# A change to a kernel

A Trainium2 kernel in Tile for eight cores. Each change is traced through the code before it is run; then its result is given, and at the end why.

## The inputs

From the reference program:

~~~python
kernel_name = 'mk_perceiver_d1_seqx_r2_7343de'
~~~

The reference program's inputs, by name, type and shape, before any split over the cores:

~~~text
x: bfloat16 [16, 64, 512]
ctx_1024: bfloat16 [16, 1601, 512]
L0_xattn_Wq: bfloat16 [512, 512]
L0_xattn_bq: bfloat16 [512]
L0_xattn_Wkv: bfloat16 [512, 1024]
L0_xattn_bkv: bfloat16 [1024]
L0_xattn_Wout: bfloat16 [512, 512]
L0_xattn_bout: bfloat16 [512]
L0_attn_Wq: bfloat16 [512, 512]
L0_attn_Wk: bfloat16 [512, 512]
L0_attn_Wv: bfloat16 [512, 512]
L0_attn_Wo: bfloat16 [512, 512]
L0_ffn_w1: bfloat16 [8, 2048, 512]
L0_ffn_w2: bfloat16 [8, 512, 1024]
L0_ffn_router_w: bfloat16 [8, 512]
~~~

## The kernel

This version passes the check below. Parts that the changes do not touch are left out, as marked.

~~~python
import ml_dtypes
import numpy as np
import concourse.bass as bass
from concourse import mybir
BF = mybir.dt.bfloat16
F32 = mybir.dt.float32
AF = mybir.ActivationFunctionType
ALU = mybir.AluOpType
AX = mybir.AxisListType
GROUPS = [list(range(8))]
SCALE = 32 ** -0.5
LC = 1601
NJ = 13
CAP = 256
L_MIN, L_MAX = 1e-18, 1e30
I16 = mybir.dt.int16
I32 = mybir.dt.int32
def input_shard_spec():
    a = ("core_a", "core_b", "hbm")
    return {
        "x": (a, None, None),
        "ctx_1024": (a, None, None),
        "L0_ffn_w1": (a, None, None),
        "L0_ffn_w2": (a, None, None),
    }
class K:
    pass
def constants():
    p = np.arange(128)
    cols = {}
    cols["ident"] = np.eye(128)
    cols["id64"] = (p[:, None] % 64 == np.arange(64)[None, :]) * 1.0
    cols["hm"] = (p[:, None] // 32 == np.arange(4)[None, :]) * 1.0
    cols["tri"] = (p[:, None] < np.arange(128)[None, :] % 64) * 1.0
    tok = np.zeros((128, 8, 2))
    tok[:64, :, 0] = p[:64, None] + 1
    tok[:64, :, 1] = 64 * np.arange(8)[None, :]
    cols["tok"] = tok.reshape(128, 16)
    cols["selm"] = (p[:, None] % 16 == 4 * np.arange(4)[None, :] + p[:, None] // 32) * 1.0
    cols["ones"] = np.ones((128, 128))
    cols["low"] = np.ones((128, 128)) * (p[:, None] < 64)
    cols["swap"] = (p[:, None] == (np.arange(128)[None, :] + 64) % 128) * 1.0
    where, off = {}, 0
    for n, v in cols.items():
        where[n] = (off, off + v.shape[1])
        off += v.shape[1]
    return np.concatenate(list(cols.values()), axis=1).astype(ml_dtypes.bfloat16), where
def setup(tc, ins, k):
    nc = tc.nc
    w = k.w
    pid = nc.sync.partition_id()
    k.wkv = [w.tile([128, 4, 128, 2], BF, name=f"wkv{g}") for g in range(4)]
    wkvs = ins["L0_xattn_Wkv"].rearrange("(k p) c -> p k c", p=128)
    k.ctxT = []
    for b in range(2):
        row = []
        for c in range(4):
            n = 512 if c < 3 else 80
            if b == 0 and c == 0:
                row.append([k.cx.tile([128, 4, 256], BF, name=f"ctxT0_0{i}") for i in range(2)])
            else:
                row.append(k.cx.tile([128, 4, n], BF, name=f"ctxT{b}_{c}"))
        k.ctxT.append(row)
    def load_ctx(b, c):
        t0, n = (c * 512, 512) if c < 3 else (LC - 80, 80)
        nc.sync.dma_start_transpose(out=k.ctxT[b][c][:], in_=ins["ctx_1024"][b, t0 : t0 + n, :])
    def load_wkv(g):
        nc.sync.dma_start(
            out=k.wkv[g][:].rearrange("p k c two -> p k (c two)"), in_=wkvs[:, :, g * 256 : (g + 1) * 256]
        )
    k.bkvrow = w.tile([1, 512, 2], BF, name="bkvrow")
    nc.scalar.dma_start(out=k.bkvrow[:], in_=ins["L0_xattn_bkv"].rearrange("(o c two) -> o c two", o=1, two=2))
    load_wkv(0)
    for i in range(2):
        nc.sync.dma_start_transpose(out=k.ctxT[0][0][i][:], in_=ins["ctx_1024"][0, i * 256 : (i + 1) * 256, :])
    for g in range(1, 4):
        load_wkv(g)
    k.xbt = w.tile([128, 512], BF, name="xbt")
    nc.sync.dma_start(out=k.xbt[:], in_=ins["x"].rearrange("b t c -> (b t) c"))
    table, where = constants()
    cst_d = nc.inline_tensor(table, name="cst_table")
    cst = w.tile([128, table.shape[1]], BF, name="cst")
    nc.sync.dma_start(out=cst[:], in_=cst_d[:, :])
    def const(n):
        return cst[:, where[n][0] : where[n][1]]
    k.ident, k.id64, k.hm = const("ident"), const("id64"), const("hm")
    k.tri, k.ones, k.selm, k.low = const("tri"), const("ones"), const("selm"), const("low")
    k.tok = const("tok").rearrange("p (c two) -> p c two", two=2)
    k.bq = w.tile([1, 512], BF, name="bq")
    nc.sync.dma_start(out=k.bq[:], in_=ins["L0_xattn_bq"].rearrange("(o c) -> o c", o=1))
    k.wq = w.tile([128, 4, 512], BF, name="wq")
    nc.sync.dma_start(out=k.wq[:], in_=ins["L0_xattn_Wq"].rearrange("(k p) c -> p k c", p=128))
    for c in range(1, 4):
        load_ctx(0, c)
    k.x16 = w.tile([64, 2, 512], BF, name="x16")
    nc.sync.dma_start(out=k.x16[:], in_=ins["x"].rearrange("b t c -> t b c"))
    k.rw = w.tile([8, 512], BF, name="rw")
    nc.sync.dma_start(out=k.rw[:], in_=ins["L0_ffn_router_w"][:, :])
    k.bout = w.tile([1, 512], BF, name="bout")
    nc.sync.dma_start(out=k.bout[:], in_=ins["L0_xattn_bout"].rearrange("(o c) -> o c", o=1))
    k.wo = w.tile([128, 4, 512], BF, name="wout")
    nc.sync.dma_start(out=k.wo[:], in_=ins["L0_xattn_Wout"].rearrange("(k p) c -> p k c", p=128))
    eye_d = nc.inline_tensor(np.eye(8).astype(ml_dtypes.bfloat16), name="eye_table")
    k.mine8 = w.tile([128, 8], BF, name="mine8")
    nc.sync.dma_start(out=k.mine8[:], in_=eye_d[bass.ds(pid, 1), :].to_broadcast([128, 8]))
    for c in range(2):
        load_ctx(1, c)
    k.lin = {}
    for nm in ("Wk", "Wv", "Wq", "Wo"):
        t = w.tile([128, 4, 512], BF, name="lin" + nm)
        nc.sync.dma_start_transpose(out=t[:], in_=ins["L0_attn_" + nm][:, :])
        k.lin[nm] = t
    for c in range(2, 4):
        load_ctx(1, c)
    k.w1T = w.tile([128, 4, 2048], BF, name="w1T")
    for i in range(4):
        nc.sync.dma_start_transpose(
            out=k.w1T[:, :, i * 512 : (i + 1) * 512], in_=ins["L0_ffn_w1"][0, i * 512 : (i + 1) * 512, :]
        )
    k.w2T = w.tile([128, 8, 512], BF, name="w2T")
    nc.sync.dma_start_transpose(out=k.w2T[:], in_=ins["L0_ffn_w2"][0])
    k.swap = w.tile([128, 128], F32, name="swap")
    k.wv = w.tile([128, 4, 512], BF, name="wv")
    for g in range(4):
        eng = nc.gpsimd if g < 2 else nc.vector
        eng.tensor_copy(k.wv[:, :, g * 128 : (g + 1) * 128], k.wkv[g][:, :, :, 1])
    nc.gpsimd.tensor_copy(k.swap[:], const("swap"))
    k.nhalf = w.tile([128, 1], F32, name="nhalf")
    nc.gpsimd.memset(k.nhalf[:], -0.5)
    k.one = w.tile([1, 128], BF, name="one")
    nc.vector.memset(k.one[:], 1.0)
    k.scrap = w.tile([1, 1], F32, name="scrap")
    nc.scalar.activation(k.scrap[:], k.one[:, 0:1], AF.Exp)
    for b in range(2):
        nc.gpsimd.memset(k.vbig[b][:, :, 32], 1.0)
    k.slot = w.tile([128, CAP], I16, name="slot")
    nc.gpsimd.iota(k.slot[:], pattern=[[1, CAP]], base=4096, channel_multiplier=0)
    k.iota = w.tile([128, 513], I16, name="iota")
    nc.gpsimd.iota(k.iota[:], pattern=[[1, 513]], base=0, channel_multiplier=0)
def rstd(tc, k, mv, tag):
    nc = tc.nc
    ve = k.t.tile([128, 2], F32, name="ve_" + tag, tag="ve")
    nc.vector.tensor_scalar(ve[:, 0:1], mv[:, 1:2], 1e-5, None, op0=ALU.add)
    nc.gpsimd.tensor_tensor(ve[:, 1:2], ve[:, 0:1], k.nhalf[:], op=ALU.pow)
    return ve[:, 1:2]
def layernorm(tc, k, src, dst, tag, wait, rest=None):
    nc = tc.nc
    st = k.t.tile([128, 2, nc.vector.BN_STATS_DIM], F32, name="st_" + tag, tag="st")
    nc.vector.bn_stats(st[:, 0, :], src)
    yield wait
    sp = k.psM.tile([128, nc.vector.BN_STATS_DIM], F32, name="stp", tag="c")
    nc.tensor.matmul(sp[:], lhsT=k.swap[:], rhs=st[:, 0, :], start=True, stop=True)
    nc.vector.tensor_copy(st[:, 1, :], sp[:])
    mv = k.t.tile([128, nc.vector.BN_AGGR_DIM], F32, name="mv_" + tag, tag="mv")
    nc.vector.bn_aggr(mv[:], st[:])
    rs = rstd(tc, k, mv, tag)
    done = nc.vector.tensor_scalar(dst, src, mv[:, 0:1], rs, op0=ALU.subtract, op1=ALU.mult)
    if rest is not None:
        full = k.t.tile([128, 256], F32, name="full", tag="full")
        off = k.t.tile([128, 1], F32, name="off", tag="off")
        nc.vector.scalar_tensor_tensor(off[:], mv[:, 0:1], -1.0, rs, op0=ALU.mult, op1=ALU.mult)
        nc.scalar.activation(full[:], src, AF.Identity, bias=off[:, 0:1], scale=rs)
        nc.vector.tensor_tensor(rest, full[:], dst, op=ALU.subtract)
    return done
def transpose2(tc, k, src, name):
    nc = tc.nc
    tp = k.psM.tile([128, 2, 128], BF, name="tp", tag="c")
    for j in range(2):
        nc.tensor.transpose(tp[:, j, :], src[:, j * 128 : (j + 1) * 128], k.ident)
    out = k.t.tile([128, 2, 128], BF, name=name, tag="xT")
    nc.vector.tensor_copy(out[:], tp[:])
    return out
def kt_cols(xT, kt):
    return xT[:, kt % 2, 64 * (kt // 2) : 64 * (kt // 2) + 64]
def queries(tc, k):
    nc = tc.nc
    bp = k.psM.tile([128, 4], F32, name="bqp", tag="c")
    for g in range(4):
# ... lines 179 to 185 left out
    k.bqc = k.w.tile([128, 4], F32, name="bqc")
    nc.vector.tensor_copy(k.bqc[:], bp[:])
    yield
    st = k.w.tile([128, nc.vector.BN_STATS_DIM], F32, name="st_q")
    nc.vector.bn_stats(st[:], k.xbt[:])
    mv = k.t.tile([128, nc.vector.BN_AGGR_DIM], F32, name="mv_q", tag="mv")
    nc.vector.bn_aggr(mv[:], st[:])
    rs = rstd(tc, k, mv, "q")
    xn = k.t.tile([128, 512], BF, name="xn1", tag="xn")
    nc.vector.tensor_scalar(xn[:], k.xbt[:], mv[:, 0:1], rs, op0=ALU.subtract, op1=ALU.mult)
    tp = k.psM.tile([128, 4, 128], BF, name="tpq", tag="c")
    for i in range(4):
        nc.tensor.transpose(tp[:, i, :], xn[:, i * 128 : (i + 1) * 128], k.ident)
    k.xnT = k.w.tile([128, 4, 128], BF, name="xn1T")
    nc.vector.tensor_copy(k.xnT[:], tp[:])
    yield
    k.QT = k.w.tile([128, 4, 2, 64], BF, name="QT")
    qp = k.psM.tile([128, 4, 128], F32, name="qp", tag="c")
# ... lines 204 to 212 left out
    nc.vector.tensor_tensor(
        k.QT[:].rearrange("p g b t -> p g (b t)"),
        qp[:],
        k.bqc[:].unsqueeze(2).to_broadcast([128, 4, 128]),
        op=ALU.add,
    )
def key_bias(tc, k):
    nc = tc.nc
    p = k.psM.tile([128, 4], F32, name="bkp", tag="c")
# ... lines 222 to 229 left out
    k.bk32 = k.w.tile([128, 4], F32, name="bk32")
    nc.vector.tensor_copy(k.bk32[:], p[:])
def value_bias(tc, k):
    nc = tc.nc
    p = k.psM.tile([128, 512], F32, name="bvp", tag="c")
    nc.tensor.matmul(p[:], lhsT=k.one[:], rhs=k.bkvrow[:, :, 1], start=True, stop=True)
    k.bv = k.w.tile([128, 512], BF, name="bv")
    nc.scalar.activation(k.bv[:], p[:], AF.Copy)
def residual(tc, k, b, dst, stop):
    nc = tc.nc
    for i, (l, r) in enumerate(((k.ident[0:64, 0:64], k.x16[:, b, :]), (k.ones[0:1, 0:64], k.bout[:]))):
        for hh in range(2):
            nc.tensor.matmul(
                dst[64 * hh : 64 * hh + 64, :],
                lhsT=l,
                rhs=r[:, hh * 256 : (hh + 1) * 256],
                start=(i == 0),
                stop=(stop and i == 1),
                skip_group_check=True,
            )
def attention(tc, k, b, mid=lambda: None):
    nc = tc.nc
    KT, V = k.KT[b], k.V[b]
    spent = [0]
    def cost(ns):
        ns, spent[0] = ns + spent[0], 0
        return ns
    def kproj(c, gs):
        src = k.ctxT[b][c]
        for g in gs:
            p = k.psM.tile([128, 512], F32, name="kp", tag="kv")
            parts = [(p[:], src)] if type(src) is not list else [(p[:, i * 256 : (i + 1) * 256], src[i]) for i in range(2)]
            for dst, part in parts:
                for kt in range(4):
                    nc.tensor.matmul(
                        dst, lhsT=k.wkv[g][:, kt, :, 0], rhs=part[:, kt, :], start=(kt == 0), stop=(kt == 3)
                    )
                    if kt == (1 if len(parts) == 1 else 3) and part is parts[0][1]:
                        yield cost(525)
            nc.scalar.activation(
# ... lines 270 to 272 left out
    def kproj_tail():
        p = k.psM.tile([128, 4, 65], F32, name="kp", tag="kv")
# ... lines 275 to 283 left out
        nc.vector.tensor_tensor(
            KT[:, :, 1536:LC], p[:], k.bk32[:].unsqueeze(2).to_broadcast([128, 4, 65]), op=ALU.add
        )
    def vproj(jt):
        c = jt // 4
        s0, n = ((jt % 4) * 128, 128) if jt < 12 else (15, 65)
        src = k.ctxT[b][c]
        if type(src) is list:
            src, s0 = src[jt // 2], s0 % 256
        p = k.psM.tile([128, 512], F32, name="vp", tag="kv")
        for kt in range(4):
# ... lines 295 to 297 left out
            if kt == 1:
                yield cost(525)
        nc.vector.tensor_tensor(V[0:n, jt, :], p[0:n, :], k.bv[0:n, :], op=ALU.add)
    def scores(u):
        jts = [2 * u, 2 * u + 1] if u < 6 else [12]
        n = 128 if u < 6 else 65
        m = len(jts)
        S = k.psA.tile([128, 4, 2, 4, 64], F32, name="S", tag="S")
# ... lines 306 to 315 left out
        P = k.pp.tile([128, 4, 2, 4, 64], BF, name="P", tag="P")
        for a in range(m) if b == 1 else (slice(0, m),):
            nc.scalar.activation(P[0:n, :, a], S[0:n, :, a], AF.Exp, scale=SCALE)
        return P, jts, n
# ... lines 320 to 328 left out
    OL = None
    Ps, sums = [], []
    for u, (jts, c, gs) in enumerate(plan):
# ... lines 332 to 342 left out
        if u == 2:
            OL = k.psA.tile([128, 2, 4, 64], F32, name=f"O{b}", tag="O")
# ... lines 345 to 361 left out
        elif b == 0:
            a = k.pp.tile([128, 4, 4, 64], BF, name="A", tag="A", bufs=4)
            nc.vector.tensor_tensor(a[:], P[:, :, 0], P[:, :, 1], op=ALU.add)
            sums.append(a[:])
            if u % 2 == 1:
                a = k.pp.tile([128, 4, 4, 64], BF, name="A", tag="A", bufs=4)
                nc.vector.tensor_tensor(a[:], sums[-2], sums[-1], op=ALU.add)
                sums[-2:] = [a[:]]
    def last():
        P, ts, n = Ps.pop()
        for a in sums:
            denominators(k, OL, 128, a)
        denominators(k, OL, n, P[0:n, :, 0])
        pv(k, OL, V, ts[0], n, P[0:n, :, 0])
        return normalise(tc, k, OL)
    return last
def pv(k, OL, V, jt, n, P):
    for g in range(4):
        for r in range(4):
            h = 4 * g + r
            k.nc.tensor.matmul(
                OL[32 * r : 32 * r + 32, 0, g, :],
                lhsT=V[0:n, jt, 32 * h : 32 * h + 32],
                rhs=P[:, r, g, :],
                start=(jt == 0 and g == 0),
                stop=(jt == 12 and g == 3),
                skip_group_check=True,
            )
def denominators(k, OL, n, P):
    for r in range(4):
        k.nc.tensor.matmul(
            OL[32 * r : 32 * r + 32, 1].rearrange("p g q -> p (g q)"),
            lhsT=k.ones[0:n, 0:32],
            rhs=P[:, r].rearrange("p g q -> p (g q)"),
            start=False,
            stop=False,
            skip_group_check=True,
        )
def normalise(tc, k, OL):
    nc = tc.nc
    ri = k.t.tile([128, 4, 64], F32, name="ri", tag="ri")
    O = k.t.tile([128, 4, 64], F32, name="Os", tag="full")
    OT = k.t.tile([128, 2, 4, 64], BF, name="OT", tag="OT")
    for h in range(2):
        g = slice(2 * h, 2 * h + 2)
        nc.vector.reciprocal(ri[:, g], OL[:, 1, g])
        nc.vector.tensor_tensor(OT[:, 0, g], OL[:, 0, g], ri[:, g], op=ALU.mult)
    nc.vector.tensor_tensor(O[:], OL[:, 0], ri[:], op=ALU.mult)
    nc.vector.tensor_tensor(OT[:, 1], O[:], OT[:, 0], op=ALU.subtract)
    return OT, ri
def softmax_flag(tc, k, ri, dst):
    nc = tc.nc
    sums = k.t.tile([128, 2], F32, name="lsum", tag="lsum")
    scrap = k.t.tile([128, 4, 64], BF, name="lscrap", tag="lscrap")
    minus = k.t.tile([128, 1], F32, name="lminus", tag="lminus")
    nc.vector.memset(minus[:], -1.0)
    nc.scalar.activation(scrap[:], ri[:], AF.Identity, bias=minus[:, 0:1], accum_out=sums[:, 0:1])
    nc.scalar.activation(scrap[:], ri[:], AF.Sign, scale=L_MAX, bias=minus[:, 0:1], accum_out=sums[:, 1:2])
    ok = k.t.tile([128, 2], F32, name="lok", tag="lok")
    nc.vector.tensor_scalar(ok[:, 0:1], sums[:, 0:1], 1 / L_MIN, None, op0=ALU.is_lt)
    nc.vector.scalar_tensor_tensor(ok[:, 1:2], sums[:, 1:2], 255.5, ok[:, 0:1], op0=ALU.is_gt, op1=ALU.mult)
    nc.vector.tensor_scalar(dst, ok[:, 1:2], -1.0, 1.0, op0=ALU.mult, op1=ALU.add)
def featuremap(tc, k, src, dst, shape, tag, alone):
    nc = tc.nc
    mn = k.t.tile(shape, F32, name="fm_mn" + tag, tag="fm_mn" + tag)
    if alone:
        nc.scalar.activation(mn[:], src, AF.Relu, scale=-1.0)
    else:
        nc.vector.tensor_scalar(mn[:], src, 0.0, -1.0, op0=ALU.min, op1=ALU.mult)
    ex = k.t.tile(shape, F32, name="fm_ex" + tag, tag="fm_ex" + tag)
    nc.scalar.activation(ex[:], mn[:], AF.Exp, scale=-1.0)
    nc.vector.scalar_tensor_tensor(dst, src, 0.0, ex[:], op0=ALU.max, op1=ALU.add)
def run(steps):
    while True:
        try:
            next(steps)
        except StopIteration as done:
            return done.value
class Fill:
    def __init__(self, steps):
        self.steps, self.debt, self.result, self.done = steps, 0, None, False
    def take(self, ns):
        self.debt += ns
        while self.debt > 0 and not self.done:
            try:
                self.debt -= next(self.steps)
            except StopIteration as end:
                self.result, self.done = end.value, True
    def finish(self):
        self.take(1e9)
        return self.result
def weave(steps, fill, least=-1e9):
    while True:
        try:
            ns = next(steps)
            fill.debt = max(fill.debt, least)
            fill.take(ns)
        except StopIteration as done:
            return done.value
def chain(tc, k, b, OT, ri, X=None):
    nc = tc.nc
    ps = k.psM
    alone = X is not None
    t2 = "kv" if alone else "c"
    def stage(bank, lhs, rhs, first, n=4):
        for i in range(n):
            for hh in range(2):
                nc.tensor.matmul(
                    bank[64 * hh : 64 * hh + 64, :],
                    lhsT=lhs(i),
                    rhs=rhs[:, i % 4, hh * 256 : (hh + 1) * 256],
                    start=(first and i == 0),
                    stop=(i == n - 1),
                    skip_group_check=True,
                )
    if alone:
        residual(tc, k, b, X, False)
    yield 1500 if alone else 2400
    if alone:
        x1 = X
        stage(X, lambda i: OT[:, i // 4, i % 4, :], k.wo, False, 8)
    else:
        xp = ps.tile([128, 256], F32, name="xp", tag="c")
        residual(tc, k, b, xp, False)
        stage(xp, lambda i: OT[:, i // 4, i % 4, :], k.wo, False, 8)
        x1 = k.t.tile([128, 256], F32, name="x1", tag="x1")
        nc.vector.tensor_copy(x1[:], xp[:])
    xn = k.t.tile([128, 256], BF, name="xn2", tag="xn")
    yield from layernorm(tc, k, x1[:], xn[:], f"a{b}", 600 if alone else 1600)
    yield 1700 if alone else 2000
    xT = transpose2(tc, k, xn, "xn2T")
    yield 450
    kp = ps.tile([128, 256], F32, name="lkp", tag=t2)
    stage(kp, lambda i: kt_cols(xT, i), k.lin["Wk"], True)
    kf = k.t.tile([128, 256], BF, name="kf", tag="kf")
    featuremap(tc, k, kp[:], kf[:], [128, 256], "k", alone)
    if not alone:
        yield 1300
    vp = ps.tile([128, 256], F32, name="lvp", tag=t2)
    stage(vp, lambda i: kt_cols(xT, i), k.lin["Wv"], True)
    vb = k.vbig[b]
    nc.scalar.activation(vb[:, :, 0:32], vp[:].rearrange("p (h d) -> p h d", d=32), AF.Copy)
    if not alone:
        yield 800
    qp = ps.tile([128, 4, 64], F32, name="lqp", tag="c")
    for g in range(4):
        for kt in range(4):
            nc.tensor.matmul(
                qp[:, g, :],
                lhsT=k.lin["Wq"][:, kt, g * 128 : (g + 1) * 128],
                rhs=kt_cols(xT, kt),
                start=(kt == 0),
                stop=(kt == 3),
            )
    qf = k.t.tile([128, 4, 64], BF, name="qf", tag="qf")
    featuremap(tc, k, qp[:], qf[:], [128, 4, 64], "q", alone)
    yield 400 if alone else 1500
    kvbd = k.t.tile([128, 4, 4, 33], BF, name="kvbd", tag="kvbd")
    hm = k.hm.unsqueeze(1).unsqueeze(3).to_broadcast([128, 2, 4, 33])
    for hh in range(2):
        h0 = 64 * hh
        if not alone and hh == 1:
            yield 500
        kvp = ps.tile([128, 2, 4, 33], F32, name="kvp", tag=t2)
        for j in range(2):
            nc.tensor.matmul(
                kvp[:, j].rearrange("p h d -> p (h d)"),
                lhsT=kf[h0 : h0 + 64, j * 128 : (j + 1) * 128],
                rhs=vb[h0 : h0 + 64, 4 * j : 4 * j + 4, :].rearrange("p h d -> p (h d)"),
                start=True,
                stop=True,
            )
        nc.vector.tensor_tensor(kvbd[:, 2 * hh : 2 * hh + 2], kvp[:], hm, op=ALU.mult)
    yield 900
    npm = ps.tile([128, 2, 4, 33], F32, name="npm", tag=t2)
    for j in range(2):
        for hh in range(2):
            nc.tensor.matmul(
                npm[64 * hh : 64 * hh + 64, j].rearrange("p h d -> p (h d)"),
                lhsT=qf[:, 2 * hh + j, :],
                rhs=kvbd[:, 2 * hh + j].rearrange("p h d -> p (h d)"),
                start=True,
                stop=True,
            )
    rd = k.t.tile([128, 2, 4], F32, name="rd", tag="rd")
    nc.vector.tensor_scalar(rd[:], npm[:, :, :, 32], 1e-6, None, op0=ALU.add)
    nc.vector.reciprocal(rd[:], rd[:])
    at = k.t.tile([128, 256], BF, name="at", tag="at")
    normed = nc.vector.tensor_tensor(
        at[:].rearrange("p (j h d) -> p j h d", j=2, h=4),
        npm[:, :, :, 0:32],
        rd[:].unsqueeze(3).to_broadcast([128, 2, 4, 32]),
        op=ALU.mult,
    )
    pay = k.t.tile([128, 10], BF, name="pay", tag="pay")
    with tc.issue_after(normed.ins):
        softmax_flag(tc, k, ri, pay[:, 8:9])
    yield 1000 if alone else 1700
    aT = transpose2(tc, k, at, "aT")
    yield 450 if alone else 900
    if alone:
        x2 = X
        stage(X, lambda i: kt_cols(aT, i), k.lin["Wo"], False)
    else:
        op = ps.tile([128, 256], F32, name="lop", tag="c")
        stage(op, lambda i: kt_cols(aT, i), k.lin["Wo"], True)
        x2 = k.t.tile([128, 256], F32, name="x2", tag="x2")
        nc.vector.tensor_add(x2[:], op[:], x1[:])
    x3 = k.t.tile([128, 256], BF, name="x3", tag="x3")
    x3r = k.t.tile([128, 256], BF, name="x3r", tag="x3r")
# ... lines 572 to 574 left out
    else:
        nc.gpsimd.tensor_copy(k.x2l[b][:], x2[:])
    nc.gpsimd.tensor_copy(pay[:, 9:10], k.w2T[:, 7, 511:512])
    yield 2100 if alone else 2000
    tp = ps.tile([128, 2, 2, 128], BF, name="tp3", tag="c")
# ... lines 580 to 584 left out
    x3T = k.t.tile([128, 2, 2, 128], BF, name="xn3T", tag="xn3T")
# ... lines 586 to 589 left out
def allgather(tc, k, every, mine, pat):
    with tc.collective(replica_groups=GROUPS, shared_outs=[every], sems=1) as cc:
        (r,) = cc.sems
        inc = cc.remote_dma_broadcast_einops(every, mine, remote_sem=r, repeat=pat)
        cc.wait_inc(r, inc, acquire=[every])
def gather_tokens(tc, k, evx, evm, x3, pay):
    with tc.collective(replica_groups=GROUPS, shared_outs=[evx[:], evm[:]], sems=2) as cc:
        a, m = cc.sems
        pat = "R p f -> S p R f"
        inc_x = cc.remote_dma_broadcast_einops(evx[:], x3[:], remote_sem=a, repeat=pat)
        inc_m = cc.remote_dma_broadcast_einops(evm[:], pay[:], remote_sem=m, repeat=pat)
        cc.wait_inc(a, inc_x, acquire=[evx[:]])
        cc.wait_inc(m, inc_m, acquire=[evm[:]])
def alltoall(tc, k, recv, send, pat):
    with tc.collective(replica_groups=GROUPS, shared_outs=[recv], sems=1) as cc:
        (r,) = cc.sems
        inc = cc.remote_dma_broadcast_einops(recv, send, remote_sem=r, rearrange=pat)
        cc.wait_inc(r, inc, acquire=[recv])
def router(tc, k, xTs, sel):
    nc = tc.nc
    gp = k.psM.tile([128, 8], F32, name="gp", tag="c")
    for hh in range(2):
        for i, xT in enumerate(xTs):
            for kt in range(4):
                nc.tensor.matmul(
                    gp[64 * hh : 64 * hh + 64, :],
                    lhsT=kt_cols(xT, kt),
                    rhs=k.rwT[:, kt, :],
# ... lines 618 to 621 left out
    mx = k.t.tile([128, 8], F32, name="mx", tag="mx")
    nc.vector.max(mx[:], lg[:])
    nc.vector.tensor_scalar(sel, lg[:], mx[:, 1:2], None, op0=ALU.is_ge)
    sh = k.t.tile([128, 8], F32, name="sh", tag="sh")
    nc.vector.tensor_scalar(sh[:], lg[:], mx[:, 0:1], None, op0=ALU.subtract)
    ex = k.t.tile([128, 8], F32, name="rex", tag="rex")
    sm = k.t.tile([128, 1], F32, name="rsm", tag="rsm")
    nc.scalar.activation(ex[:], sh[:], AF.Exp, accum_out=sm[:])
    return sel, ex, sm
def combine_weights(tc, k, b, route):
    nc = tc.nc
    sel, ex, sm = route
    nc.vector.reciprocal(sm[:], sm[:])
    cb = k.t.tile([128, 8], F32, name="cb", tag="cb")
    nc.vector.tensor_tensor(cb[:], sel, ex[:], op=ALU.mult)
    nc.vector.tensor_scalar(cb[:], cb[:], sm[:, 0:1], 0.5, op0=ALU.mult, op1=ALU.mult)
    D = k.D[b]
    for e in range(8):
        nc.gpsimd.tensor_scalar(D[:, e, :], k.id64, cb[:, e : e + 1], None, op0=ALU.mult)
    return D
def positions(tc, k, f, ev):
    nc = tc.nc
    tmp = f.tile([128, 8, 8], BF, name="seltmp", tag="seltmp")
    nc.vector.tensor_tensor(
        tmp[:], ev[:, :, 0:8], k.mine8[:].unsqueeze(1).to_broadcast([128, 8, 8]), op=ALU.mult
    )
    mn = f.tile([128, 8], F32, name="mine", tag="mine")
    nc.vector.tensor_reduce(mn[:], tmp[:], axis=AX.X, op=ALU.add)
    mb = f.tile([128, 2, 8], BF, name="mineb", tag="mineb")
    nc.vector.tensor_copy(mb[:, 0, :], mn[:])
    inc = f.tile([128, 8], F32, name="minc", tag="minc")
    nc.vector.tensor_tensor_scan(inc[:], k.ones[:, 0:8], mn[:], 0.0, op0=ALU.mult, op1=ALU.add)
    last = nc.vector.tensor_tensor(mb[:, 1, :], inc[:], mn[:], op=ALU.subtract)
    return mn, mb, last
def slots(tc, k, f, mask, ps, tag, half=lambda ins: None):
    nc = tc.nc
    mn, mb, _ = mask
    pp = ps.tile([128, 24], F32, name="posp", tag=tag, bufs=1)
    nc.tensor.matmul(pp[:, 0:8], lhsT=k.tri, rhs=mb[:, 0, :], start=True, stop=False)
    nc.tensor.matmul(pp[:, 0:8], lhsT=k.low, rhs=mb[:, 1, :], start=False, stop=True)
    pos = f.tile([128, 8], F32, name="pos", tag="pos")
    nc.vector.scalar_tensor_tensor(pos[:], mn[:], 4096.0, pp[:, 0:8], op0=ALU.mult, op1=ALU.add)
    oh = f.tile([128, 8, CAP], BF, name="oh", tag="oh", bufs=1)
    for c in range(8):
        made = nc.vector.tensor_scalar(oh[:, c, :], k.slot[:], pos[:, c : c + 1], None, op0=ALU.is_equal)
        if c == 3:
            half(made.ins)
    return oh, made
def token_map(tc, k, f, oh, ps, tag, bufs=2):
    nc = tc.nc
    ns = CAP // 128
    tp = ps.tile([128, ns, 2], F32, name="tokp", tag=tag, bufs=bufs)
# ... lines 674 to 682 left out
    tk = f.tile([128, ns], F32, name="tk", tag="tk")
    nc.vector.tensor_reduce(tk[:], tp[:], axis=AX.X, op=ALU.add)
    oht = f.tile([128, ns, 512], BF, name="oht", tag="oht", bufs=1)
    for st in range(ns):
        nc.vector.tensor_scalar(oht[:, st, :], k.iota[:, 1:513], tk[:, st : st + 1], None, op0=ALU.is_equal)
    return oht
def general_flag(tc, k, f, b, ev, ps, tag):
    nc = tc.nc
    se = f.tile([128, 16], BF, name="flagin", tag="flagin")
    ne = f.tile([128, 8], F32, name="flagn", tag="flagn")
    nc.vector.tensor_reduce(ne[:], ev[:, :, 0:8].rearrange("p c e -> p e c"), axis=AX.X, op=ALU.add)
    nc.vector.tensor_copy(se[:, 0:8], ne[:])
    nc.vector.tensor_copy(se[:, 8:16], ev[:, :, 8])
    fp = ps.tile([128, 16], F32, name="flagp", tag=tag, bufs=1)
    nc.tensor.matmul(fp[:], lhsT=k.ones, rhs=se[:], start=True, stop=True)
    fl = f.tile([1, 16], F32, name="flagf", tag="flagf")
    nc.vector.tensor_scalar(fl[:, 0:8], fp[0:1, 0:8], 2.0 * CAP, None, op0=ALU.is_gt)
    nc.vector.tensor_scalar(fl[:, 8:16], fp[0:1, 8:16], 0.0, None, op0=ALU.is_gt)
    nc.vector.tensor_reduce(k.flag[0:1, b : b + 1], fl[:], axis=AX.X, op=ALU.add)
def ffn_gather(tc, k, ev, oh, f, banks, dve=True):
    nc = tc.nc
    xs = f.tile([128, 2, 2, CAP], BF, name="xs", tag="xs", bufs=1)
    gx = [ps.tile([128, 2, CAP], F32, name=f"gx{dh}", tag=tag) for dh, (ps, tag) in enumerate(banks)]
    for dt in range(2):
        for c in range(8):
            for dh in range(2):
# ... lines 709 to 716 left out
                )
            if c == 7 and not dve:
                for dh in range(2):
                    nc.scalar.activation(xs[:, dh, dt], gx[dh][:, dt], AF.Copy)
# ... lines 721 to 726 left out
def ffn_hidden(tc, k, b, xs):
    nc = tc.nc
    f = k.f2
    y = f.tile([128, 8, CAP], BF, name="y", tag="y", bufs=1)
    for i in range(8):
        gp = k.psF.tile([128, CAP], F32, name="gate", tag="g")
        up = k.psF.tile([128, CAP], F32, name="up", tag="u")
# ... lines 734 to 744 left out
        th = f.tile([128, CAP], BF, name="th", tag="th")
        nc.scalar.activation(th[:], gp[:], AF.Tanh, scale=0.5)
        sg = f.tile([128, CAP], F32, name="sg", tag="sg")
        nc.vector.scalar_tensor_tensor(sg[:], th[:], 1.0, gp[:], op0=ALU.add, op1=ALU.mult)
        if b == 0 and i < 7:
            us = f.tile([128, CAP], F32, name="us", tag="us")
            nc.scalar.activation(us[:], up[:], AF.Copy)
            nc.gpsimd.tensor_tensor(y[:, i, :], sg[:], us[:], op=ALU.mult)
        else:
            nc.vector.tensor_tensor(y[:, i, :], sg[:], up[:], op=ALU.mult)
    return y
def ffn_out(tc, k, b, y, oht):
# ... lines 757 to 759 left out
    yo = f.tile([128, ns, 512], BF, name="yo", tag="yo", bufs=1)
    for st in range(ns):
        o2 = k.psF.tile([128, 512], F32, name="o2", tag="gu"[st % 2])
# ... lines 763 to 772 left out
    send = k.fy.tile([128, 8, 256], BF, name="ysend", tag="ysend", bufs=1)
    for half in range(2):
        zs = [k.psF.tile([128, 2, 256], F32, name="z", tag="gu"[i]) for i in range(2)]
        for st in range(ns):
            for i in range(2):
                for ci in range(2):
                    c = half * 4 + i * 2 + ci
                    for hh in range(2):
                        nc.tensor.matmul(
                            zs[i][64 * hh : 64 * hh + 64, ci, :],
                            lhsT=oht[:, st, c * 64 : (c + 1) * 64],
                            rhs=yo[:, st, hh * 256 : (hh + 1) * 256],
                            start=(st == 0 and ci == 0),
                            stop=(st == ns - 1 and ci == 1),
# ... lines 787 to 796 left out
def finish(tc, k, b, recv, D, out, ps, tag):
    nc = tc.nc
    fp = ps.tile([128, 256], F32, name="fp", tag=tag, bufs=1)
    for e in range(8):
        for hh in range(2):
            h0 = 64 * hh
            nc.tensor.matmul(
                fp[h0 : h0 + 64, :],
# ... lines 805 to 809 left out
    fin = k.fy.tile([128, 256], BF, name="fin", tag="fin")
    nc.vector.tensor_add(fin[:], fp[:], k.x2l[b][:])
    fe = k.fy.tile([128, 8, 256], BF, name="fe", tag="fe", bufs=1)
    allgather(tc, k, fe[:], fin[:], "R p f -> S p R f")
    ov = out.rearrange("(R b) t (hh f) -> b hh t R f", b=2, hh=2)
    for hh in range(2):
        nc.sync.dma_start(out=ov[b, hh], in_=fe[64 * hh : 64 * hh + 64])
PIECES = ((0, 256), (256, 128), (384, 128))
def ffn_out_split(tc, k, y, oht, recvs, cc):
# ... lines 819 to 821 left out
    for j, (c0, n) in enumerate(PIECES):
        yo.append(f.tile([128, 2, n], BF, name=f"yo{j}", tag=f"yos{j}", bufs=1))
        send.append(f.tile([128, 8, n // 2], BF, name=f"ysend{j}", tag=f"ysend{j}", bufs=1))
    def second(j, st):
        c0, n = PIECES[j]
        o2 = k.psF.tile([128, n], F32, name="o2", tag="gu"[st])
# ... lines 828 to 839 left out
    def scatter(j):
        m = PIECES[j][1] // 2
        z = [k.psF.tile([128, 4, m], F32, name="z", tag="gu"[i]) for i in range(2)]
# ... lines 843 to 872 left out
def finish_split(tc, k, b, j, recv, fin, fe, cc):
# ... lines 874 to 876 left out
    for q in range(2):
        h0 = 64 * q
        fp = k.psM.tile([128, m], F32, name="fp", tag="kv")
# ... lines 880 to 896 left out
def slow_attention(tc, k, b):
    nc = tc.nc
    KT, V = k.KT[b], k.V[b]
    mx = k.sl.tile([64, 16, 4], F32, name="smx", tag="smx")
    for g in range(4):
        for r in range(4):
            for c in range(4):
                n = 512 if c < 3 else 65
                sp = k.psM.tile([64, 512], F32, name="sp", tag="kv")
# ... lines 906 to 913 left out
    nm = k.sl.tile([64, 16], F32, name="snm", tag="snm")
    nc.vector.reduce_max(nm[:], mx[:], axis=AX.X)
    nc.vector.tensor_scalar(nm[:], nm[:], -1.0, None, op0=ALU.mult)
    hl = k.sl.tile([64, 4, 2, 16], BF, name="shl", tag="shl")
# ... lines 918 to 921 left out
    mt = k.psM.tile([128, 64], BF, name="smt", tag="kv")
    nc.tensor.transpose(mt[:], hl[:].rearrange("q i j h -> q (i j h)"), k.ident[0:64, 0:64])
    mbd = k.sl.tile([128, 4, 64], BF, name="smbd", tag="smbd")
    mts = k.sl.tile([128, 64], BF, name="smts", tag="smts")
    nc.vector.tensor_copy(mts[:], mt[:])
    nc.vector.tensor_tensor(
        mbd[:],
        mts[:].unsqueeze(1).to_broadcast([128, 4, 64]),
        k.selm.unsqueeze(2).to_broadcast([128, 4, 64]),
        op=ALU.mult,
    )
    O = k.psS.tile([128, 2, 4, 64], F32, name="sO", tag="sO")
    for jt in range(NJ):
        n = 128 if jt < 12 else 65
        S = k.psS.tile([128, 4, 512], F32, name="sS", tag="sS")
        for r in range(4):
            nc.tensor.matmul(
# ... lines 939 to 941 left out
                start=True,
                stop=False,
                skip_group_check=True,
            )
        for g in range(4):
            for r in range(4):
                nc.tensor.matmul(
                    S[0:n, r, g * 64 : (g + 1) * 64],
                    lhsT=KT[32 * r : 32 * r + 32, g, jt * 128 : jt * 128 + n],
                    rhs=k.QT[32 * r : 32 * r + 32, g, b, :],
                    start=False,
                    stop=(g == 3),
                    skip_group_check=True,
                )
        P = k.sl.tile([128, 4, 256], BF, name="sP", tag="sP")
# ... lines 957 to 961 left out
def dense_ffn(tc, k, b, ev):
    nc = tc.nc
    xa = k.sl.tile([128, 2, 2, 8, 64], BF, name="xa", tag="xa")
    for c in range(8):
        tp = k.psM.tile([128, 2, 128], BF, name="dtp", tag="kv")
# ... lines 967 to 971 left out
    y = k.sl.tile([128, 8, 512], BF, name="dy", tag="dy")
    for i in range(8):
        gp = k.psM.tile([128, 512], F32, name="dgate", tag="kv")
        up = k.psS.tile([128, 512], F32, name="dup", tag="sO")
# ... lines 976 to 984 left out
        th = k.sl.tile([128, 512], BF, name="dth", tag="dth")
        nc.scalar.activation(th[:], gp[:], AF.Tanh, scale=0.5)
        sg = k.sl.tile([128, 512], F32, name="dsg", tag="dsg")
        nc.vector.scalar_tensor_tensor(sg[:], th[:], 1.0, gp[:], op0=ALU.add, op1=ALU.mult)
        nc.vector.tensor_tensor(y[:, i, :], sg[:], up[:], op=ALU.mult)
    send = k.sl.tile([128, 8, 256], BF, name="dsend", tag="dsend")
    for c in range(8):
        o2 = k.psM.tile([128, 256], F32, name="do2", tag="kv")
        for kt in range(8):
            for hh in range(2):
                nc.tensor.matmul(
                    o2[64 * hh : 64 * hh + 64, :],
                    lhsT=y[:, kt, c * 64 : (c + 1) * 64],
                    rhs=k.w2T[:, kt, hh * 256 : (hh + 1) * 256],
                    start=(kt == 0),
                    stop=(kt == 7),
# ... lines 1001 to 1003 left out
def slow_path(tc, k, out):
    for b in range(2):
        OT, ri = slow_attention(tc, k, b)
        X = k.psS.tile([128, 256], F32, name="sX", tag="sO") if b == 1 else None
        x3, pay, route = run(chain(tc, k, b, OT, ri, X))
        ev = k.sl.tile([128, 8, 256], BF, name="sev", tag="sev")
        evm = k.sl.tile([128, 8, 10], BF, name="sevm", tag="sevm")
        gather_tokens(tc, k, ev, evm, x3, pay)
        D = combine_weights(tc, k, b, route)
        send = dense_ffn(tc, k, b, ev)
        recv = k.sl.tile([128, 8, 256], BF, name="srecv", tag="srecv")
        alltoall(tc, k, recv[:], send[:], "R p S f -> S p R f")
        k.fy = k.sl
        finish(tc, k, b, recv, D, out, k.psM, "c")
def kernel(tc, ins, outs):
# ... lines 1019 to 1026 left out
    ):
        k.w, k.t = w, t
        class PS:
            def tile(self, shape, dt, name, tag, bufs=None):
                return psM0.tile(shape, dt, name=name, tag=tag, bufs=2 if tag == "kv" else 1)
        k.psM = PS()
        k.x2l = [w.tile([128, 256], BF, name=f"x2l{b}") for b in range(2)]
        k.D = [w.tile([128, 8, 64], BF, name=f"D{b}") for b in range(2)]
        k.vbig = [w.tile([128, 8, 33], BF, name=f"vbig{b}") for b in range(2)]
        k.KT = [w.tile([128, 4, LC], BF, name=f"KT{b}") for b in range(2)]
        k.V = [w.tile([128, NJ, 512], BF, name=f"V{b}") for b in range(2)]
        k.flag = w.tile([1, 2], F32, name="flag")
        flagi = w.tile([1, 1], I32, name="flagi")
        with tc.sbuf_pool(name="f1", bufs=1) as f1:
            k.f1 = f1
            evs = [f1.tile([128, 8, 256], BF, name=f"ev{b}") for b in range(2)]
            evm = [f1.tile([128, 8, 10], BF, name=f"evm{b}") for b in range(2)]
            with (
                tc.sbuf_pool(name="cx", bufs=1) as cx,
                tc.psum_pool(name="psA", bufs=1) as psA,
                tc.sbuf_pool(name="pp", bufs=2) as pp,
            ):
                k.cx, k.psA, k.pp = cx, psA, pp
                setup(tc, ins, k)
                order = tc.manual_schedule(engines={mybir.EngineType.PE})
                with order:
                    warm = psM0.tile([128, 512], F32, name="warm", tag="c")
                    wz = pp.tile([128, 512], BF, name="wz", tag="P")
# ... lines 1055 to 1074 left out
                    rp = k.psM.tile([128, 4, 8], BF, name="rwp", tag="c")
                    for kt in range(4):
                        nc.tensor.transpose(rp[:, kt, :], k.rw[:, kt * 128 : (kt + 1) * 128], k.ident[0:8, 0:8])
                    k.rwT = w.tile([128, 4, 8], BF, name="rwT")
# ... lines 1079 to 1083 left out
                    def mid():
                        gx0.append(ffn_gather(tc, k, evs[0], oh0, f1, [(k.psM, "kv"), (k.psM, "kv")], False))
                        for i in range(8):
                            next(gx0[0])
                    att1 = Fill(attention(tc, k, 1, mid))
                    att1.take(1800)
                    OT, ri = last()
                    x3, pay, route = weave(chain(tc, k, 0, OT, ri), att1, 0)
                    gather_tokens(tc, k, evs[0], evm[0], x3, pay)
                    combine_weights(tc, k, 0, route)
                    att1.debt = 0
                    att1.take(900)
                    mask = positions(tc, k, f1, evm[0])
                    with tc.issue_after(mask[2].ins):
                        att1.take(2000)
                    def half(ins):
                        with tc.issue_after(ins):
                            att1.debt = 0
                            att1.take(1000)
                    oh0, made = slots(tc, k, f1, mask, k.psM, "c", half)
                    with tc.issue_after(made.ins):
                        last = att1.finish()
                    OT, ri = last()
            with (
                tc.psum_pool(name="psF", bufs=2, reuse_waits="tile") as psF,
                tc.sbuf_pool(name="fy", bufs=2, reuse_waits="tile") as fy,
            ):
                k.psF, k.fy, k.f2 = psF, fy, fy
                recv0 = fy.tile([128, 8, 256], BF, name="yrecv0", bufs=1)
                rsplit = [
                    fy.tile([128, 8, n // 2], BF, name=f"yrecv1{j}", bufs=1) for j, (_, n) in enumerate(PIECES)
                ]
                def first():
                    xs = yield from gx0[0]
                    y = yield from ffn_hidden(tc, k, 0, xs)
                    oht0 = token_map(tc, k, f1, oh0, psF, "u")
                    yield 500
                    return (yield from ffn_out(tc, k, 0, y, oht0))
                with tc.manual_schedule(engines={mybir.EngineType.PE}):
                    fill = Fill(first())
                    X = psF.tile([128, 256], F32, name="X", tag="f", bufs=1)
                    x3, pay, route = weave(chain(tc, k, 1, OT, ri, X), fill, 0)
                    gather_tokens(tc, k, evs[1], evm[1], x3, pay)
                    combine_weights(tc, k, 1, route)
                    fill.debt = 0
                    fill.take(2600)
                    mask = positions(tc, k, fy, evm[1])
                    oh1, _ = slots(tc, k, fy, mask, k.psM, "c")
                    fill.debt = 0
                    fill.take(700)
                    xs1 = run(ffn_gather(tc, k, evs[1], oh1, fy, [(k.psM, "kv"), (k.psM, "kv")]))
                    send = fill.finish()
                    alltoall(tc, k, recv0[:], send[:], "R p S f -> S p R f")
                    oht1 = token_map(tc, k, fy, oh1, k.psM, "c")
                    hidden = ffn_hidden(tc, k, 1, xs1)
                    for i in range(8):
                        next(hidden)
                    general_flag(tc, k, fy, 0, evm[0], k.psM, "kv")
                    for i in range(8):
                        next(hidden)
                    general_flag(tc, k, fy, 1, evm[1], k.psM, "kv")
                    nc.vector.tensor_tensor(k.flag[:, 0:1], k.flag[:, 0:1], k.flag[:, 1:2], op=ALU.add)
                    nc.vector.tensor_copy(flagi[:], k.flag[:, 0:1])
                    for i in range(6):
                        next(hidden)
                    finish(tc, k, 0, recv0, k.D[0], out, psF, "f")
                    y1 = run(hidden)
                    fins = [fy.tile([128, n], BF, name=f"fin1{j}", bufs=1) for j, (_, n) in enumerate(PIECES)]
                    fes = [evs[0][:, :, c0 % 256 : c0 % 256 + n] for c0, n in PIECES]
                    ov = out.rearrange("(R b) t c -> b t R c", b=2)[1]
                    bufs = [a[:] for a in rsplit] + [evs[0][:]]
                    with tc.collective(replica_groups=GROUPS, shared_outs=bufs, sems=2 * len(PIECES)) as cc:
                        ffn_out_split(tc, k, y1, oht1, rsplit, cc)
                        for j in range(len(PIECES)):
                            finish_split(tc, k, 1, j, rsplit[j], fins[j], fes[j], cc)
                    for j in range(2):
                        eng = nc.scalar if j == 0 else nc.sync
                        eng.dma_start(out=ov[:, :, j * 256 : (j + 1) * 256], in_=evs[0][64 * j : 64 * j + 64])
        flag = nc.values_load(flagi[0:1, 0:1], min_val=0, max_val=64)
        with tc.If(flag > 0):
            with tc.psum_pool(name="psS", bufs=1) as psS0, tc.sbuf_pool(name="sl", bufs=1) as sl0:
                class One:
                    def __init__(self, pool):
                        self.pool = pool
                    def tile(self, shape, dt, name, tag, bufs=None):
                        return self.pool.tile(shape, dt, name=name, tag=tag, bufs=1)
                k.psS, k.sl = One(psS0), One(sl0)
                slow_path(tc, k, out)
~~~

## The check

Each version is built for the chip and then run in the instruction-level simulator with its race detector on. The run must end, and the outputs must be finite and agree with the reference within bounds. A version can fail by a data race, a semaphore race, a deadlock, NaN or inf, wrong values, a read of memory that it has not written, or a refusal by the build. The simulator fills memory that was never written with NaN and refuses most reads of bytes that still belong to an earlier tile. Tile gives a tile its slot at its first write; tiles of one tag take their slots in the order in which the code first writes them, while other ready work may be reordered; a deadlock over slots is found when the kernel is built. The race detector takes semaphore waits and drains, with what follows from them, as order. Queue order serves between TensorE's matmuls and transposes, except in the row-tile case below; on another engine it does not order a compute instruction's write after an earlier compute instruction's read, whatever the distance. It also counts as data races, when nothing orders them, two engines on one PSUM bank and 32-partition quadrant, reads included; two matmuls from different row tiles of one tiling mode into one bank and quadrant; and two Pool instructions in which different Q7 cores both read or both write the same 16 partitions, the cores being counted from each operand's start partition. A wait on an engine's compute instruction covers its earlier compute instructions. Most reads of SBUF or PSUM bytes last written under another tensor's name are refused, padding included.

## Change 1, to the kernel above

~~~diff
--- before.py
+++ after.py
@@ -65,12 +65,12 @@
         t0, n = (c * 512, 512) if c < 3 else (LC - 80, 80)
         nc.sync.dma_start_transpose(out=k.ctxT[b][c][:], in_=ins["ctx_1024"][b, t0 : t0 + n, :])
     def load_wkv(g):
-        nc.sync.dma_start(
+        nc.scalar.dma_start(
             out=k.wkv[g][:].rearrange("p k c two -> p k (c two)"), in_=wkvs[:, :, g * 256 : (g + 1) * 256]
         )
+    load_wkv(0)
     k.bkvrow = w.tile([1, 512, 2], BF, name="bkvrow")
     nc.scalar.dma_start(out=k.bkvrow[:], in_=ins["L0_xattn_bkv"].rearrange("(o c two) -> o c two", o=1, two=2))
-    load_wkv(0)
     for i in range(2):
         nc.sync.dma_start_transpose(out=k.ctxT[0][0][i][:], in_=ins["ctx_1024"][0, i * 256 : (i + 1) * 256, :])
     for g in range(1, 4):
@@ -98,6 +98,16 @@
     nc.sync.dma_start(out=k.rw[:], in_=ins["L0_ffn_router_w"][:, :])
     k.bout = w.tile([1, 512], BF, name="bout")
     nc.sync.dma_start(out=k.bout[:], in_=ins["L0_xattn_bout"].rearrange("(o c) -> o c", o=1))
+    xh = k.cx.tile([128, 2, 256], BF, name="xh")
+    for hh in range(2):
+        c = slice(hh * 256, (hh + 1) * 256)
+        nc.sync.dma_start(out=xh[64 * hh : 64 * hh + 64, 0, :], in_=ins["x"][0, :, c])
+        nc.sync.dma_start(
+            out=xh[64 * hh : 64 * hh + 64, 1, :],
+            in_=ins["L0_xattn_bout"].rearrange("(o c) -> o c", o=1)[:, c].to_broadcast([64, 256]),
+        )
+    k.xres = k.cx.tile([128, 256], F32, name="xres")
+    nc.gpsimd.tensor_tensor(k.xres[:], xh[:, 0, :], xh[:, 1, :], op=ALU.add)
     k.wo = w.tile([128, 4, 512], BF, name="wout")
     nc.sync.dma_start(out=k.wo[:], in_=ins["L0_xattn_Wout"].rearrange("(k p) c -> p k c", p=128))
     eye_d = nc.inline_tensor(np.eye(8).astype(ml_dtypes.bfloat16), name="eye_table")
@@ -482,10 +492,9 @@
         stage(X, lambda i: OT[:, i // 4, i % 4, :], k.wo, False, 8)
     else:
         xp = ps.tile([128, 256], F32, name="xp", tag="c")
-        residual(tc, k, b, xp, False)
-        stage(xp, lambda i: OT[:, i // 4, i % 4, :], k.wo, False, 8)
+        stage(xp, lambda i: OT[:, i // 4, i % 4, :], k.wo, True, 8)
         x1 = k.t.tile([128, 256], F32, name="x1", tag="x1")
-        nc.vector.tensor_copy(x1[:], xp[:])
+        nc.vector.tensor_add(x1[:], xp[:], k.xres[:])
     xn = k.t.tile([128, 256], BF, name="xn2", tag="xn")
     yield from layernorm(tc, k, x1[:], xn[:], f"a{b}", 600 if alone else 1600)
     yield 1700 if alone else 2000
~~~

### Trace

**1. Hunks in order.**
- `load_wkv`: the queue of the four `k.wkv[g]` loads becomes `nc.scalar`; destinations and sources are unchanged.
- `load_wkv(0)` now precedes the `bkvrow` load, also on `nc.scalar`.
- New `xh`, `[128, 2, 256]` bf16, in pool `cx`, with four DMAs on `nc.sync`. New `k.xres`, `[128, 256]` F32, in `cx`, with one GpSimd add.
- In `chain`, the branch with `alone` false: `residual(...)` is dropped, `stage` gets `first=True`, and `tensor_copy` becomes `tensor_add(x1, xp, k.xres)`. PSUM tag `"c"` is kept.

**2. Does the queue move disturb the weight loads?**
There are four plain copies: g=0 covers columns 0..255, g=1 covers 256..511, and g=3 covers 768..1023. Nothing is transposed or cast, so the Scalar queue's hardware descriptors are legal for them. The transposing loads all stay on `nc.sync`, so there is still one transposing stream. Readers such as `k.wkv[g][:, :, :, 1]` name the same tiles, and Tile derives their semaphore waits from those accesses. A shared FIFO is not needed, and completion order between the queues is not assumed. Closed.

**3. Is `xh` completely written before the add?**
For hh=0, `c` is 0..255. Partitions 0..63, plane 0, receive `x[0, :, 0:256]`, shape `[64, 256]`; plane 1 receives the first 256 bias values broadcast to 64 rows. For hh=1, partitions 64..127 receive columns 256..511 of each. The four rectangles are disjoint and fill all 128 × 2 × 256 elements. A broadcast is on the source side, which the Trainium skill permits to repeat in a DMA. Destinations name each element once.

The add reads `xh[:, 0, :]` and `xh[:, 1, :]`, both in SBUF from partition 0, and writes F32 SBUF. GpSimd touches no PSUM. Its preceding and following Pool instructions use other tiles (`wv`, `swap`), and the tracked DMA writes gate its reads. Closed by the four writes.

**4. Does removing `residual` leave bits uncleared?**
`stage(xp, ..., True, 8)` runs i=0..7. At i=0, hh=0 writes partitions 0..63 with `start=True`, and hh=1 writes 64..127 with `start=True`. These are different quadrants, so neither clears the other. At i=4, `i % 4` selects weight block 0 again with the second, low-order half of `OT`, and `start` is false. At i=7, `stop` is true. Every output column is overwritten first and then accumulated. The group is sound.

**5. Is the sum still the same value?**
Previously row 64·hh+t received `x16[t, b, hh*256 + f]` plus `bout[hh*256 + f]`. Now `xres` holds exactly that for batch 0 in F32. Both calls reaching this branch use b=0: the main `chain(tc, k, 0, OT, ri)`, and in `slow_path` b=0 with `X` None. Batch 1 passes an `X`, so it takes the `alone` branch and still calls `residual`. Only rounding order can differ.

The Vector add has one PSUM input and one SBUF input, which is within the limit of one PSUM tensor input. Values close.

**6. Does the extra 2 KiB fit?**
The printed tiles, padded to 32 bytes: `w` 134,304; `f1` 16,992; old `cx` 25,856; `pp` with P at 2 × 4,096 and A at 4 × 2,048, 16,384; `t`, if one buffer per tag, about 16,448. That gives about 209,984. `xh` is 1,024 and `xres` 1,024, for about 212,032, against about 208 KiB. That is under the limit by about 800 bytes, but the buffer count of `t` is in left-out lines (`kernel`). The total cannot be formed exactly, so a small risk remains open.

**7. How long must `k.xres` live?**
It comes from `k.cx.tile(...)`. Pool `cx` is opened with `psA` and `pp`, and closed after `OT, ri = last()`, before `fy` opens. The main b=0 `chain` runs inside this scope: `weave(chain(tc, k, 0, OT, ri), att1, 0)` is before the close. Its read is good.

The second caller is `slow_path`, traced under `with tc.If(flag > 0):` after `cx`, `f1` and `fy` have all closed. For b=0, `X` is None, so it emits `nc.vector.tensor_add(x1[:], xp[:], k.xres[:])`. Previously this branch read `k.x16`, `k.ident`, `k.ones` and `k.bout`, all from `w`, which stays open. Now it reads a tile of a closed pool.

**8. Can the untaken branch excuse it?**
The flag is nonzero only for more than 256 tokens on an expert or a softmax failure, so the simulator may well skip the body. The Python body is nevertheless traced at build time: the `If` is a runtime branch, and the read is registered as an access of `xres`.

**9. What does the late access do to the order?**
A tile's release depends on all its accessors. The slow-path read is one of them, and lies inside the `If` unit. The space of `cx` is passed to later pools: `fy` with `recv0`, `ysend`, `y`, `rsplit` and others is opened when `cx` closes, and step 6 shows there is far too little spare SBUF to place `fy` without that space. `y` and `yo` alone take 4,096 + 2,048 bytes, and two `ysend`-sized tiles 8,192 more.

So `fy` writes wait for the release of `cx`'s bytes, `xres` included. That release waits for the `If` body. The `If` needs `flagi`, which comes from `general_flag(tc, k, fy, ...)`, whose tiles `flagin`, `flagn` and `flagf` are in `fy`; it also follows the `fy` work in program order. The chain closes on itself: `fy` → flag → slow path → `xres` release → `fy`.

**10. Alternative forms.**
If release were fixed at pool exit instead, the slow-path read would be of bytes handed to other tiles, or the builder would reject use of a closed pool's tile outright. Which guard acts first is not printed. If neither acted and the branch were skipped, the run would pass.

**11. Weighing.**
Queue move, coverage, accumulation and values close. The certain defect is that `k.xres` is read by `slow_path` after `cx` has ended. It is met at build, on every schedule. With releases following all accessors, the forecast is a wait cycle over slots found when the kernel is built; a builder refusal is the second possibility.

Verdict before the run: it deadlocks (chance of passing: 21 in 100).

### Result

The version deadlocked.

~~~text
concourse.bass_interp.DeadlockException: Deadlock detected!
Tile gate_1977 (needed by I-1979, InstMatmult from kernel.py::745) is waiting for a slot of tag 'g' of pool 'psF' (bufs=2); all of that tag's slots are held by gate_1915, gate_1951.
If the tiles on a line above must be live at the same time, raise bufs= for their tag or give some of them another tag.
Core 0, ins I-1878, BassTilePoolBoundary (release boundary of pool cx) from kernel.py::1054 deadlocked waiting for instruction I-3659, InstTensorTensor from kernel.py::497 to complete in instruction I-1878
Core 0, ins I-1878, BassTilePoolBoundary (release boundary of pool cx) from kernel.py::1054 deadlocked waiting for instruction I-5524, BassTileRelease from test.py::544 to start in instruction I-1878
Core 0, ins I-1882, BassTilePoolBoundary (alloc boundary of pool fy) from kernel.py::1118 deadlocked waiting for instruction I-1878, BassTilePoolBoundary (release boundary of pool cx) from kernel.py::1054 to start in instruction I-1882
Core 0, ins I-1945, InstActivation from kernel.py::755 deadlocked waiting for instruction I-1882, BassTilePoolBoundary (alloc boundary of pool fy) from kernel.py::1118 to complete in instruction I-1945
Core 0, ins I-1947, InstTensorScalarPtr from kernel.py::757 deadlocked waiting for instruction I-1882, BassTilePoolBoundary (alloc boundary of pool fy) from kernel.py::1118 to complete in instruction I-1947
Core 0, ins I-1947, InstTensorScalarPtr from kernel.py::757 deadlocked waiting for instruction I-1945, InstActivation from kernel.py::755 to complete in instruction I-1947
Core 0, ins I-1949, InstActivation from kernel.py::760 deadlocked waiting for instruction I-1882, BassTilePoolBoundary (alloc boundary of pool fy) from kernel.py::1118 to complete in instruction I-1949
Core 0, ins I-1950, InstTensorTensor from kernel.py::761 deadlocked waiting for instruction I-1949, InstActivation from kernel.py::760 to complete in instruction I-1950
[cut]
~~~

## Trying a fix

Steps 7 and 9 found it: I-1878, the release boundary of `cx`, waits for I-3659 (kernel.py::497), likely the slow path's `tensor_add` on `k.xres`; I-1882, the `fy` alloc boundary, waits for I-1878. Restoring `residual` there avoids enlarging `w` during `fy`.

~~~diff
--- before.py
+++ after.py
@@ -493,7 +493,12 @@
     else:
         xp = ps.tile([128, 256], F32, name="xp", tag="c")
-        stage(xp, lambda i: OT[:, i // 4, i % 4, :], k.wo, True, 8)
+        if k.xres is None:
+            residual(tc, k, b, xp, False)
+        stage(xp, lambda i: OT[:, i // 4, i % 4, :], k.wo, k.xres is not None, 8)
         x1 = k.t.tile([128, 256], F32, name="x1", tag="x1")
-        nc.vector.tensor_add(x1[:], xp[:], k.xres[:])
+        if k.xres is None:
+            nc.vector.tensor_copy(x1[:], xp[:])
+        else:
+            nc.vector.tensor_add(x1[:], xp[:], k.xres[:])
     xn = k.t.tile([128, 256], BF, name="xn2", tag="xn")
     yield from layernorm(tc, k, x1[:], xn[:], f"a{b}", 600 if alone else 1600)
@@ -1012,4 +1017,5 @@
     return send
 def slow_path(tc, k, out):
+    k.xres = None
     for b in range(2):
         OT, ri = slow_attention(tc, k, b)
~~~

The last access of `xres` becomes the batch 0 `chain` inside the scope of `cx`, so the boundary no longer depends on the `If`. The slow path reads only `w` tiles for its residual and starts its group there. No pool grows, and the 2 KiB of step 6 were apparently placed already, since scheduling reached `psF`. A fault hidden behind the deadlock, such as a tight first-phase order, remains the small risk. Chance of passing: 88 in 100.

The patched version passed the check.

The run confirms that no access of `xres` now holds the release of `cx`, and that `xh` and `xres` fit; it does not show that the slow path was executed, and the patched version was not run on a chip. The patch cures the fault and adds no order. It gives up the change in one place: the slow path's b=0 `chain` runs the `residual` matmuls again. Allocating `xres` in `w` is another place to mend, untried.

## Why change 1 failed

The rule that decides comes from the message: a pool's release boundary waits for every access of its tiles, those traced after the pool has closed included. Before the change the shared branch of `chain` read `k.x16`, `k.ident`, `k.ones` and `k.bout`, whose pool `w` is still open when `slow_path` is traced, so no access of a `cx` tile came after the close. The `gate` line of the message is a symptom.

On a chip. The build stops while the instructions are being ordered, so no program exists and nothing reaches a chip.

The trace in hindsight. The forecast was right. Step 7 decided it by following `xres` to its second caller, and step 9 closed the cycle; the message bears both out.

Step 3: "preceding and following Pool instructions use other tiles (`wv`, `swap`)" is false; in code order the `wv` and `swap` copies both come after the `xres` add.

Step 6 counts `w` 1,024 bytes too high: its printed tiles, padded to 32 bytes, come to 133,280. The step also rested partly on left-out lines and left the space open. The patched version keeps `xh` and `xres`, so its pass settles that doubt: they fit.

The alternatives of step 10 did not occur. The queue move, closed in step 2, stays in the patched version.

To carry over. When a change makes a shared helper read a tile of a scoped pool, list every caller of the helper, those traced under a runtime `If` included. A caller traced after the pool has closed holds that pool's release, and can deadlock the pools opened in between.
